# A change to a kernel

A Trainium2 kernel in Tile for eight cores. Each change is traced through the code before it is run; then its result is given, and at the end why.

## The inputs

From the reference program:

~~~python
kernel_name = 'mk_macaron_d1_jaxref_r8_72aaf0'
_drawn_inputs = setup_float32
def setup_float32(seed: int=0):
    np.random.seed(seed)
    _w = jnp.asarray
    def _L0_attn_setup():
        import jax, jax.numpy as jnp
        import numpy as np
        N_HEADS = 16
        ROPE_BASE = 10000.0
        def _rope(x):
            B, L, H, Dh = x.shape
            half = Dh // 2
            inv_freq = 1.0 / ROPE_BASE ** (jnp.arange(0, half, dtype=jnp.float32) / half)
            ang = jnp.arange(L, dtype=jnp.float32)[:, None] * inv_freq[None, :]
            cos = jnp.concatenate([jnp.cos(ang), jnp.cos(ang)], axis=-1).astype(x.dtype)
            sin = jnp.concatenate([jnp.sin(ang), jnp.sin(ang)], axis=-1).astype(x.dtype)
            cos = cos[None, :, None, :]
            sin = sin[None, :, None, :]
            x1, x2 = (x[..., :half], x[..., half:])
            rot = jnp.concatenate([-x2, x1], axis=-1)
            return x * cos + rot * sin
        key = jax.random.key(0)
        k1, k2, k3 = jax.random.split(key, 3)
        B, L, D = (2, 256, 128)
        x = jax.random.normal(k1, (B, L, D), dtype=jnp.float32)
        w_qkv = jax.random.normal(k2, (3 * D, D), dtype=jnp.float32) * D ** (-0.5)
        w_out = jax.random.normal(k3, (D, D), dtype=jnp.float32) * D ** (-0.5)
        return {'x': x, 'w_qkv': w_qkv, 'w_out': w_out}
    _L0_attn_in = _L0_attn_setup()
    def _L0_ffn_setup():
        import jax, jax.numpy as jnp
        import numpy as np
        B, S, D, E, F = (2, 256, 128, 14, 256)
        key = jax.random.key(0)
        k = jax.random.split(key, 4)
        h = jax.random.normal(k[0], (B, S, D), dtype=jnp.float32)
        router_w = jax.random.normal(k[1], (D, E), dtype=jnp.float32) * 0.02
        w1 = jax.random.uniform(k[2], (E, D, F), dtype=jnp.float32, minval=-1.0, maxval=1.0) * float(np.sqrt(6.0 / D))
        w2 = jax.random.uniform(k[3], (E, F, D), dtype=jnp.float32, minval=-1.0, maxval=1.0) * float(np.sqrt(6.0 / F))
        b1 = jnp.zeros((E, F), dtype=jnp.float32)
        b2 = jnp.zeros((E, D), dtype=jnp.float32)
        return {'h': h, 'router_w': router_w, 'w1': w1, 'b1': b1, 'w2': w2, 'b2': b2}
    _L0_ffn_in = _L0_ffn_setup()
    _d = {'L0_attn_x': _L0_attn_in['x'], 'L0_attn_w_qkv': _L0_attn_in['w_qkv'], 'L0_attn_w_out': _L0_attn_in['w_out'], 'L0_ffn_router_w': _L0_ffn_in['router_w'], 'L0_ffn_w1': _L0_ffn_in['w1'], 'L0_ffn_b1': _L0_ffn_in['b1'], 'L0_ffn_w2': _L0_ffn_in['w2'], 'L0_ffn_b2': _L0_ffn_in['b2']}
    _x0 = _d['L0_attn_x']
    _d['L0_attn_x'] = jax.random.normal(jax.random.fold_in(jax.random.key(0), 1), (4, 1024, 128), dtype=_x0.dtype)
    del _x0
    return _d
def setup_float32(seed=0):
    import zlib
    import numpy as np
    out = dict(_drawn_inputs(seed))
    spreads = {'L0_ffn_b1': (0.0, 0.711), 'L0_ffn_b2': (0.0, 0.684)}
    factors = {}
    for name, (base, spread) in spreads.items():
        noise = np.random.default_rng([zlib.crc32(name.encode()), seed]).standard_normal(out[name].shape)
        drawn = base * np.exp(spread * noise) if base else spread * noise
        out[name] = jnp.asarray(drawn.astype(out[name].dtype))
    for name, factor in factors.items():
        out[name] = (out[name] * factor).astype(out[name].dtype)
    return out
def setup_inputs():
    return {k: jnp.asarray(v).astype(jnp.bfloat16) for k, v in setup_float32(0).items()}
~~~

## The kernel

This version passes the check below.

~~~python
from functools import partial
import numpy as np
import ml_dtypes
import concourse.tile as tile
from concourse import mybir
import concourse.bass as bass
from concourse.libnrt import (
    PhysicalAddress,
    get_dma_mask_from_physical,
    logical_to_physical_core_id,
)
BF = mybir.dt.bfloat16
F32 = mybir.dt.float32
U32 = mybir.dt.uint32
AF = mybir.ActivationFunctionType
OP = mybir.AluOpType
ENG = mybir.EngineType
NE = 14
SCALE = 8.0 ** -0.5
def input_shard_spec():
    return {"L0_attn_x": (("core_a", "core_b"), "hbm", None)}
def _tables():
    p = np.arange(128)
    d = p % 8
    inv = 1.0 / 10000.0 ** (np.arange(4, dtype=np.float32) / 4.0)
    ang = np.arange(1024, dtype=np.float32)[:, None] * inv[None, :].astype(np.float32)
    perm = (4 * np.arange(128)[None, :] + np.arange(4)[:, None]).reshape(-1)
    perm = np.concatenate([perm, 512 + perm])
    c, s = np.cos(ang)[perm], np.sin(ang)[perm]
    cos = c[:, d % 4].T
    sin = s[:, d % 4].T
    tab = np.zeros((2, 128, 1024), np.float32)
    for h in range(2):
        tab[h, :, :512] = cos[:, h * 512 : h * 512 + 512]
        tab[h, :, 512:] = sin[:, h * 512 : h * 512 + 512]
    cf = np.zeros((128, 160), np.float32)
    cf[:, :14] = np.arange(14)[None, :]
    for j in range(4):
        cf[:, 14 + j] = ((p % 32) // 8 == j).astype(np.float32)
    cf[:, 18:22] = -0.5
    cf[:, 22] = np.e
    cf[:, 32:160] = np.eye(128)
    cb = np.eye(128).astype(np.float32)
    sel = np.zeros((NE, NE, 128), np.float32)
    for e in range(NE):
        sel[e, e, :] = 1.0
    bf = ml_dtypes.bfloat16
    blob = np.concatenate([cf.view(bf), cb.astype(bf)], axis=1)
    return tab.astype(bf), blob, sel.astype(bf)
def kernel(tc, ins, outs):
    nc = tc.nc
    x_in, out = ins["L0_attn_x"], outs[0]
    tab_np, cb_np, sel_np = _tables()
    tab_d = nc.inline_tensor(tab_np, name="rope_tab")
    cb_d = nc.inline_tensor(cb_np, name="const_bf16")
    sel_d = nc.inline_tensor(sel_np, name="const_sel")
    pid = nc.sync.partition_id()
    with (
        tc.sbuf_pool(name="const", bufs=1) as cp,
        tc.sbuf_pool(name="work", bufs=2) as wp,
        tc.sbuf_pool(name="probs", bufs=6) as prp,
        tc.psum_pool(name="ps", bufs=1) as pp,
    ):
        x0 = cp.tile([128, 4, 128], BF, name="x0")
        nc.sync.dma_start(out=x0[:], in_=x_in[0].rearrange("(p t) d -> p t d", t=4))
        cblob = cp.tile([128, 448], BF, name="cblob")
        nc.scalar.dma_start(out=cblob[:], in_=cb_d[:, :])
        w1 = cp.tile([128, NE, 256], BF, name="w1")
        nc.sync.dma_start(out=w1[:], in_=ins["L0_ffn_w1"][:, :, :].rearrange("e d f -> d e f"))
        rw = cp.tile([128, NE], BF, name="rw")
        nc.scalar.dma_start(out=rw[:], in_=ins["L0_ffn_router_w"][:, :])
        sel = cp.tile([NE, NE, 128], BF, name="sel")
        nc.scalar.dma_start(out=sel[:], in_=sel_d[:, :, :])
        bias = cp.tile([NE, 384], BF, name="bias")
        wq = cp.tile([128, 4, 128], BF, name="wq")
        nc.scalar.dma_start(
            out=wq[:, :3], in_=ins["L0_attn_w_qkv"][:, :].rearrange("(c p) d -> p c d", p=128)
        )
        nc.scalar.dma_start(out=wq[:, 3], in_=ins["L0_attn_w_out"][:, :])
        w2 = cp.tile([128, NE, 2, 128], BF, name="w2")
        nc.sync.dma_start(
            out=w2[:], in_=ins["L0_ffn_w2"][:, :, :].rearrange("e (p c) d -> p e c d", c=2)
        )
        tab = cp.tile([128, 1024], BF, name="tab")
        nc.sync.dma_start(
            out=tab[:], in_=tab_d[bass.ds(pid % 2, 1), :, :].rearrange("o p f -> p (o f)")
        )
        cf = cblob[:, :320].bitcast(F32)
        ident = cblob[:, 320:448]
        identf = cf[:, 32:160]
        iota = cf[:, :NE]
        neghalf = cf[:, 18:22]
        w1v = w1[:].rearrange("d e (f c) -> d e c f", c=2)
        b1v = bias[:, :256].rearrange("e (f c) -> e c f", c=2)
        b2v = bias[:, 256:]
        warm = cp.tile([128, 512], BF, name="warm")
        nc.vector.memset(warm[:], 0.0)
        def keep_warm(k, tag="acc"):
            pz = pp.tile([128, 512], F32, tag=tag, name="pz")
            for _ in range(k):
                nc.tensor.matmul(pz[:], warm[:, :128], warm[:], start=True, stop=True)
        vaug = cp.tile([128, 8, 4, 4, 32], BF, name="vaug")
        vflat = vaug[:].rearrange("p k i (w jj) c -> p k (i w) jj c", jj=2)
        nc.gpsimd.memset(vaug[:, :4], 0.0)
        nc.vector.memset(vaug[:, 4:], 0.0)
        for jj in range(2):
            nc.gpsimd.memset(vflat[:, :, :, jj, 16 * jj + 8 : 16 * jj + 9], 1.0)
        nc.gpsimd.dma_start(out=bias[:, :256], in_=ins["L0_ffn_b1"][:, :])
        nc.gpsimd.dma_start(out=bias[:, 256:], in_=ins["L0_ffn_b2"][:, :])
        wT = cp.tile([128, 6, 128], BF, name="wT")
        def prep_weights():
            pw = pp.tile([128, 4, 128], BF, tag="o", name="pw")
            for c in range(4):
                nc.tensor.transpose(pw[:, c], wq[:, c], ident)
            nc.scalar.copy(wT[:, :4], pw[:])
            for c in range(2):
                src = wT[:, c].rearrange("p (h t u) -> p h t u", t=2, u=4)
                dst = wT[:, 4 + c].rearrange("p (h t u) -> p h t u", t=2, u=4)
                nc.gpsimd.tensor_scalar(dst[:, :, 0], src[:, :, 1], -1.0, 1.0, op0=OP.mult, op1=OP.mult)
                nc.gpsimd.tensor_copy(dst[:, :, 1], src[:, :, 0])
        def layernorm(xs, T):
            st = wp.tile([128, T, 6], F32, tag=f"st{T}", name="st")
            mv = wp.tile([128, T, 2], F32, tag=f"mv{T}", name="mv")
            for t in range(T):
                nc.vector.bn_stats(st[:, t], xs[:, t])
            for t in range(T):
                nc.vector.bn_aggr(mv[:, t], st[:, t])
            ve = wp.tile([128, T], F32, tag=f"ve{T}", name="ve")
            nc.vector.tensor_scalar(ve[:], mv[:, :, 1], 1e-5, None, op0=OP.add)
            rs = wp.tile([128, T], F32, tag=f"rs{T}", name="rs")
            nc.gpsimd.tensor_tensor(rs[:], ve[:], neghalf[:, :T], op=OP.pow)
            yield
            h = wp.tile([128, T, 128], BF, tag=f"h{T}", name="h")
            for t in range(T):
                nc.vector.tensor_scalar(
                    h[:, t], xs[:, t], mv[:, t, 0:1], rs[:, t : t + 1], op0=OP.subtract, op1=OP.mult
                )
            return h
        def transposed(h, T, key):
            ps = pp.tile([128, T, 128], BF, tag="m", name="psT")
            for t in range(T):
                nc.tensor.transpose(ps[:, t], h[:, t], ident)
            hT = wp.tile([128, T * 128], BF, tag=f"hT{key}", name="hT")
            nc.vector.tensor_copy(hT[:], ps[:].rearrange("p t n -> p (t n)"))
            return hT
        def front(xs, T, use_act):
            n = T * 128
            h = yield from layernorm(xs, T)
            yield
            hT = transposed(h, T, f"f{T}")
            yield
            lg = pp.tile([128, T, 16], F32, tag="m", name="lg")
            for t in range(T):
                nc.tensor.matmul(lg[:, t, :NE], hT[:, t * 128 : t * 128 + 128], rw[:], start=True, stop=True)
            ls = wp.tile([128, T, NE], F32, tag=f"ls{T}", name="ls")
            nc.vector.tensor_copy(ls[:], lg[:, :, :NE])
            mx = wp.tile([128, T, 8], F32, tag=f"mx{T}", name="mx")
            ix = wp.tile([128, T, 8], U32, tag=f"ix{T}", name="ix")
            oh = wp.tile([128, T, NE], BF, tag=f"oh{T}", name="oh")
            for t in range(T):
                nc.vector.max(mx[:, t], ls[:, t])
            for t in range(T):
                nc.vector.max_index(ix[:, t], mx[:, t], ls[:, t])
            ixf = wp.tile([128, T], F32, tag=f"ixf{T}", name="ixf")
            nc.vector.tensor_copy(ixf[:], ix[:, :, 0])
            for t in range(T):
                nc.vector.tensor_scalar(oh[:, t], iota, ixf[:, t : t + 1], None, op0=OP.is_equal)
            yield
            po = pp.tile([NE, n], BF, tag="m", name="po")
            for t in range(T):
                nc.tensor.transpose(po[:, t * 128 : t * 128 + 128], oh[:, t], ident)
            ohT = wp.tile([NE, n], BF, tag=f"ohT{T}", name="ohT")
            nc.vector.tensor_copy(ohT[:], po[:])
            yield
            sh = wp.tile([128, T, NE], F32, tag=f"sh{T}", name="sh")
            nc.gpsimd.tensor_tensor(
                sh[:], ls[:], mx[:, :, 0:1].to_broadcast([128, T, NE]), op=OP.subtract
            )
            ex = wp.tile([128, T, NE], F32, tag=f"ex{T}", name="ex")
            if use_act:
                nc.scalar.activation(ex[:], sh[:], AF.Exp)
            else:
                nc.gpsimd.tensor_tensor(
                    ex[:], cf[:, 22:23].unsqueeze(1).to_broadcast([128, T, NE]), sh[:], op=OP.pow
                )
            return hT[:], ohT[:], ex
        def gate(ex, T):
            sm = wp.tile([128, T], F32, tag=f"sm{T}", name="sm")
            nc.vector.reduce_sum(sm[:], ex[:], axis=mybir.AxisListType.X)
            gw = wp.tile([128, T], F32, tag=f"gw{T}", name="gw")
            nc.vector.reciprocal(gw[:], sm[:])
            nc.vector.tensor_scalar(gw[:], gw[:], 0.5, None, op0=OP.mult)
            return gw
        def masks_by_dma(ohT, T):
            n = T * 128
            M = wp.tile([128, NE, n], BF, tag=f"M{T}", name="M")
            dr = tc.dram_tile([NE, n], BF)
            nc.sync.dma_start(out=dr[:, :], in_=ohT)
            nc.sync.dma_start(
                out=M[:].rearrange("p e n -> p (e n)"),
                in_=dr.rearrange("e n -> (e n)").unsqueeze(0).to_broadcast([128, NE * n]),
            )
            return M
        def moe_up(T, hT, ohT, M, hid_tag, per):
            n = T * 128
            xm = wp.tile([128, NE, n], BF, tag=f"xm{T}", name="xm")
            hid = pp.tile([128, 2, n], F32, tag=hid_tag, name="hid")
            by_pe = M is None
            if by_pe:
                M = wp.tile([128, NE, n], BF, tag=f"M{T}", name="M")
            chunks = [range(e0, min(e0 + per, NE)) for e0 in range(0, NE, per)]
            def prepare(es):
                ee = slice(es[0], es[-1] + 1)
                if by_pe:
                    pm = pp.tile([128, per, n], F32, tag="S", name="pm", bufs=2)
                    for e in es:
                        nc.tensor.matmul(pm[:, e - es[0]], sel[:, e], ohT, start=True, stop=True)
                    nc.scalar.copy(M[:, ee], pm[:, : len(es)])
                nc.vector.tensor_tensor(
                    xm[:, ee], M[:, ee], hT.unsqueeze(1).to_broadcast([128, len(es), n]), op=OP.mult
                )
            def up(es):
                for e in es:
                    for c in range(2):
                        nc.tensor.matmul(
                            hid[:, c], w1v[:, e, c], xm[:, e], start=(e == 0 and c == 0), stop=False,
                            skip_group_check=True,
                        )
            lead = 2 if by_pe else len(chunks)
            for k in range(min(lead, len(chunks))):
                prepare(chunks[k])
            if not by_pe:
                yield
            for k in range(len(chunks)):
                if k + lead < len(chunks):
                    prepare(chunks[k + lead])
                up(chunks[k])
                yield
            for c in range(2):
                nc.tensor.matmul(hid[:, c], b1v[:, c], ohT, start=False, stop=(c == 1), skip_group_check=True)
            return hid, M
        def moe_gelu(hid, T):
            g = wp.tile([128, 2, T * 128], BF, tag=f"g{T}", name="g")
            nc.scalar.activation(g[:], hid[:], AF.Gelu)
            return g
        def moe_down(xs, T, res, ohT, ex, M, g, on_act):
            n = T * 128
            gm = wp.tile([128, NE, 2, n], BF, tag=f"gm{T}", name="gm")
            po2 = pp.tile([128, n], F32, tag="o", name="po2")
            step = 2 if T == 2 else 4
            gw = None
            for e0 in range(0, NE, step):
                ne = min(step, NE - e0)
                nc.vector.tensor_tensor(
                    gm[:, e0 : e0 + ne],
                    M[:, e0 : e0 + ne].unsqueeze(2).to_broadcast([128, ne, 2, n]),
                    g[:].unsqueeze(1).to_broadcast([128, ne, 2, n]),
                    op=OP.mult,
                )
                for e in range(e0, e0 + ne):
                    for c in range(2):
                        first = e == 0 and c == 0
                        if T == 1:
                            nc.tensor.matmul(po2[:], gm[:, e, c], w2[:, e, c], start=first, stop=False)
                        else:
                            nc.tensor.matmul(po2[:], w2[:, e, c], gm[:, e, c], start=first, stop=False)
                if e0 + ne < NE:
                    yield
            gw = gate(ex, T)
            if T == 1:
                nc.tensor.matmul(po2[:], ohT, b2v, start=False, stop=True)
                nc.vector.scalar_tensor_tensor(
                    res[:, 0], po2[:], gw[:, 0:1], xs[:, 0], op0=OP.mult, op1=OP.add
                )
                return
            nc.tensor.matmul(po2[:], b2v, ohT, start=False, stop=True)
            yield
            oT = wp.tile([128, n], BF, tag=f"oT{T}", name="oT")
            if on_act:
                nc.scalar.copy(oT[:], po2[:])
            else:
                nc.vector.tensor_copy(oT[:], po2[:])
            pb = pp.tile([128, T, 128], BF, tag="m", name="pb")
            for t in range(T):
                nc.tensor.transpose(pb[:, t], oT[:, t * 128 : t * 128 + 128], ident)
            yield
            for t in range(T):
                nc.vector.scalar_tensor_tensor(
                    res[:, t], pb[:, t], gw[:, t : t + 1], xs[:, t], op0=OP.mult, op1=OP.add
                )
        def run(g):
            while True:
                try:
                    next(g)
                except StopIteration as s:
                    return s.value
        x1 = cp.tile([128, 4, 128], F32, name="x1")
        qm = cp.tile([128, 4, 512], BF, name="qm")
        kvo = [cp.tile([128, 512], BF, name=f"kvo{g}") for g in range(2)]
        kvr = [cp.tile([128, 512], BF, name=f"kvr{g}") for g in range(2)]
        def qkv(g):
            ts = slice(2 * g, 2 * g + 2)
            h2 = yield from layernorm(x1[:, ts], 2)
            hT = transposed(h2, 2, "a")
            pq = pp.tile([128, 2, 2, 256], F32, tag="S", name="pq", bufs=2)
            for rot in range(2):
                for c in range(2):
                    nc.tensor.matmul(pq[:, rot, c], wT[:, (1 - c) + 4 * rot], hT[:], start=True, stop=True)
            pv = pp.tile([128, 2, 128], F32, tag="m", name="pv")
            for t in range(2):
                nc.tensor.matmul(pv[:, t], hT[:, t * 128 : t * 128 + 128], wT[:, 2], start=True, stop=True)
            nc.scalar.copy(kvo[g][:, 256:], pv[:].rearrange("p t d -> p (t d)"))
            yield
            s = slice(g * 256, g * 256 + 256)
            cos, sin = tab[:, s], tab[:, 512 + g * 256 : 768 + g * 256]
            a = wp.tile([128, 2, 256], F32, tag="ra", name="ra")
            b = wp.tile([128, 2, 256], F32, tag="rb", name="rb")
            nc.vector.tensor_tensor(a[:], pq[:, 0], cos.unsqueeze(1).to_broadcast([128, 2, 256]), op=OP.mult)
            nc.vector.tensor_tensor(b[:], pq[:, 1], sin.unsqueeze(1).to_broadcast([128, 2, 256]), op=OP.mult)
            nc.vector.tensor_tensor(kvo[g][:, :256], a[:, 0], b[:, 0], op=OP.add)
            q = wp.tile([128, 256], BF, tag="q", name="q")
            nc.vector.tensor_tensor(q[:], a[:, 1], b[:, 1], op=OP.add)
            for j in range(4):
                nc.vector.tensor_scalar(qm[:, j, s], q[:], cf[:, 14 + j : 15 + j], None, op0=OP.mult)
        def expand_v(src, slot):
            v = src[:, 256:].rearrange("p (t iw jj d) -> p t iw jj d", t=2, iw=8, jj=2)
            for jj in range(2):
                nc.gpsimd.tensor_copy(
                    vflat[:, 2 * slot : 2 * slot + 2, :, jj, 16 * jj : 16 * jj + 8], v[:, :, :, jj]
                )
        def phys(logical):
            return PhysicalAddress.from_phys(logical_to_physical_core_id(logical))
        def hop(arm, rank):
            base = arm.logical - arm.logical % 8
            dst = phys(base + rank)
            return dst, get_dma_mask_from_physical(arm.pa.phys, dst.phys)
        def exchange(g):
            with tc.collective(
                replica_groups=[list(range(8))], shared_outs=[kvr[g][:]], sems=1, stream=f"x{g}"
            ) as cc:
                (rs,) = cc.sems
                for arm in tc.SwitchCoreId([ENG.Pool], n=128):
                    dst, mask = hop(arm, arm.logical % 8 ^ 1)
                    cc.remote_dma(
                        kvr[g][:], kvo[g][:], remote_sem=rs, pid=dst.pnc, routing_id=dst.rid,
                        dma_engine_mask=mask,
                    )
                    cc.wait_inc(rs, mask.bit_count(), acquire=[kvr[g][:]])
        def both(main, side):
            side = list(side)
            for _ in main:
                for g in list(side):
                    try:
                        next(g)
                    except StopIteration:
                        side.remove(g)
            return side
        def alternate(*gens):
            both(gens[0], gens[1:])
            for g in gens[1:]:
                run(g)
        class Result:
            def __init__(self, g):
                self.g, self.v = g, None
            def __iter__(self):
                self.v = yield from self.g
        def dummy(func):
            d = wp.tile([128, 1], F32, tag="dummy", name="dummy")
            nc.scalar.activation(d[:], cf[:, 22:23], func)
        order = tc.manual_schedule(engines={ENG.PE, ENG.Activation, ENG.DVE})
        order.__enter__()
        ts = [slice(0, 2), slice(2, 4)]
        dummy(AF.Exp)
        keep_warm(12)
        fr = [Result(front(x0[:, ts[g]], 2, True)) for g in range(2)]
        f0, f1 = (iter(f) for f in fr)
        next(f0)
        next(f1)
        next(f0)
        next(f0)
        keep_warm(3)
        next(f1)
        next(f0)
        next(f1)
        keep_warm(3)
        next(f0)
        keep_warm(2)
        next(f1)
        run(f0)
        next(f1)
        run(f1)
        dummy(AF.Gelu)
        hT0, ohT0, ex0 = fr[0].v
        hT1, ohT1, ex1 = fr[1].v
        M1 = masks_by_dma(ohT1, 2)
        hid0, M0 = run(moe_up(2, hT0, ohT0, None, "hid", 4))
        g0 = moe_gelu(hid0, 2)
        u1 = Result(moe_up(2, hT1, ohT1, M1, "acc", 2))
        i1 = iter(u1)
        for _ in range(4):
            next(i1)
        prep_weights()
        run(moe_down(x0[:, ts[0]], 2, x1[:, ts[0]], ohT0, ex0, M0, g0, True))
        def second():
            yield from i1
            hid1, _ = u1.v
            g1 = moe_gelu(hid1, 2)
            dummy(AF.Exp)
            yield from moe_down(x0[:, ts[1]], 2, x1[:, ts[1]], ohT1, ex1, M1, g1, False)
            yield from send(1)
        def send(g):
            yield from qkv(g)
            expand_v(kvo[g], 2 * g)
            exchange(g)
            expand_v(kvr[g], 2 * g + 1)
        sec = second()
        both(send(0), [sec])
        x2 = cp.tile([128, 4, 128], F32, name="x2")
        xo = cp.tile([128, 4, 128], BF, name="xo")
        kts = []
        for g in range(2):
            for src in (kvo[g], kvr[g]):
                kts += [src[:, :128], src[:, 128:256]]
        side = []
        def attention(blocks):
            pend = None
            for t0, T, done in blocks:
                QB = T * 128
                nk = 512 // QB
                qs = slice(t0 * 128, t0 * 128 + QB)
                acc = None
                for k0 in range(0, 8, nk):
                    for j in range(4):
                        pts = []
                        for ih in range(2):
                            sp = pp.tile([128, 2, nk, QB], F32, tag="S", name="sp", bufs=2)
                            for kk in range(nk):
                                for i2 in range(2):
                                    i = ih * 2 + i2
                                    r = slice(32 * i, 32 * i + 32)
                                    nc.tensor.matmul(
                                        sp[:, i2, kk], kts[k0 + kk][r], qm[r, j, qs], start=True, stop=True
                                    )
                            pt = prp.tile([128, 2, nk, QB], BF, tag="pt", name="pt")
                            nc.scalar.activation(pt[:], sp[:], AF.Exp, scale=SCALE)
                            pts.append(pt)
                            if ih == 0:
                                yield
                        if pend:
                            pend()
                        if acc is None:
                            acc = pp.tile([128, 2, QB], F32, tag="acc", name="acc")
                        pend = partial(weigh, acc, pts, k0, j, nk, t0, T, done)
                        yield
            pend()
        def weigh(acc, pts, k0, j, nk, t0, T, done):
            last = k0 + nk == 8 and j == 3
            for kk in range(nk):
                for i in range(4):
                    r = slice(32 * i, 32 * i + 32)
                    nc.tensor.matmul(
                        acc[r, j // 2], vaug[:, k0 + kk, i, j], pts[i // 2][:, i % 2, kk],
                        start=(k0 == 0 and kk == 0 and j == 0), stop=last and kk == nk - 1,
                        skip_group_check=True,
                    )
            if last:
                of = wp.tile([128, 2, T * 128], F32, tag=f"of{T}", name="of")
                nc.vector.tensor_copy(of[:], acc[:])
                side.append(chain(normalise(of, t0, T), done))
        def normalise(of, t0, T):
            for t in range(T):
                pt_ = pp.tile([128, 2, 128], F32, tag="m", name="ptT")
                for w in range(2):
                    nc.tensor.transpose(pt_[:, w], of[:, w, t * 128 : t * 128 + 128], identf)
                pt5 = pt_[:].rearrange("p w (i jj c) -> p w i jj c", i=4, jj=2)
                rc = wp.tile([128, 2, 8], F32, tag="rc", name="rc")
                nc.vector.reciprocal(rc[:], pt_[:].rearrange("p w (h c) -> p w h c", c=16)[:, :, :, 8])
                ot = wp.tile([128, 128], BF, tag="ot", name="ot")
                o5 = ot[:].rearrange("p (i w jj d) -> p i w jj d", i=4, w=2, jj=2)
                rc5 = rc[:].rearrange("p w (i jj) -> p w i jj", jj=2)
                for w in range(2):
                    nc.vector.tensor_tensor(
                        o5[:, :, w], pt5[:, w, :, :, :8],
                        rc5[:, w].unsqueeze(3).to_broadcast([128, 4, 2, 8]), op=OP.mult,
                    )
                yield
                pa = pp.tile([128, 128], BF, tag="m", name="pa")
                nc.tensor.transpose(pa[:], ot[:], ident)
                at = wp.tile([128, 128], BF, tag="at", name="at")
                nc.vector.tensor_copy(at[:], pa[:])
                yield
                pj = pp.tile([128, 128], F32, tag="m", name="pj")
                nc.tensor.matmul(pj[:], at[:], wT[:, 3], start=True, stop=True)
                nc.vector.tensor_tensor(x2[:, t0 + t], pj[:], x1[:, t0 + t], op=OP.add)
        def ffn2_up(t0, T):
            hT, ohT, ex = yield from front(x2[:, t0 : t0 + T], T, True)
            M = masks_by_dma(ohT, T)
            for _ in range(6):
                yield
            hid, _ = yield from moe_up(T, hT, ohT, M, "hid", 2 * (3 - T))
            yield
            return hid, M, ohT, ex
        def ffn2_down(t0, T, hid, M, ohT, ex):
            g = moe_gelu(hid, T)
            yield
            s = slice(t0, t0 + T)
            yield from moe_down(x2[:, s], T, xo[:, s], ohT, ex, M, g, False)
        def early():
            hid, M, ohT, ex = yield from ffn2_up(0, 2)
            yield from ffn2_down(0, 2, hid, M, ohT, ex)
            yield
            gather(0)
        def last():
            hT, ohT, ex = yield from front(x2[:, 3:4], 1, False)
            hid, M = yield from moe_up(1, hT, ohT, None, "acc", 8)
            g = moe_gelu(hid, 1)
            yield
            yield from moe_down(x2[:, 3:4], 1, xo[:, 3:4], ohT, ex, M, g, False)
        def chain(*gens):
            for g in gens:
                yield from g
        allx = [cp.tile([128, 7, 256], BF, name=f"allx{p}") for p in range(2)]
        outv = out[:, :, :].rearrange("b (h p t) d -> p (b h) (t d)", h=2, t=4)
        def gather(p):
            xof = xo[:, 2 * p : 2 * p + 2].rearrange("p t d -> p (t d)")
            cols = slice(256 * p, 256 * p + 256)
            with tc.collective(
                replica_groups=[list(range(8))], shared_outs=[allx[p][:]], sems=1, stream=f"gather{p}"
            ) as cc:
                (rs,) = cc.sems
                for arm in tc.SwitchCoreId([ENG.Pool], n=128):
                    rank = arm.logical % 8
                    if rank != 0:
                        dst, mask = hop(arm, 0)
                        cc.remote_dma(
                            allx[p][:, rank - 1], xof, remote_sem=rs, pid=dst.pnc, routing_id=dst.rid,
                            dma_engine_mask=mask,
                        )
                    else:
                        cc.wait_entry_barrier(synchronizes=[])
                        base = arm.logical
                        tot = 0
                        for r in range(1, 8):
                            tot += get_dma_mask_from_physical(phys(base + r).phys, arm.pa.phys).bit_count()
                        cc.wait_inc(rs, tot, acquire=[allx[p][:]])
            if p == 0:
                nc.gpsimd.dma_start(out=outv[:, 0, cols], in_=xof)
                nc.gpsimd.dma_start(out=outv[:, 1:8, cols], in_=allx[p][:])
            else:
                nc.sync.dma_start(out=outv[:, 0, cols], in_=xof)
                nc.sync.dma_start(out=outv[:, 1:5, cols], in_=allx[p][:, :4])
                nc.scalar.dma_start(out=outv[:, 5:8, cols], in_=allx[p][:, 4:])
        for p in range(2):
            nc.gpsimd.memset(allx[p][:], 0.0)
        mid = Result(ffn2_up(2, 1))
        side.append(sec)
        for _ in attention([(0, 2, early()), (2, 1, iter(mid)), (3, 1, last())]):
            for g in list(side):
                try:
                    next(g)
                except StopIteration:
                    side.remove(g)
        end = side.pop()
        for g in side:
            run(g)
        alternate(end, ffn2_down(2, 1, *mid.v))
        order.__exit__(None, None, None)
        gather(1)
~~~

## The check

Each version is built for the chip and then run in the instruction-level simulator with its race detector on. The run must end, and the outputs must be finite and agree with the reference within bounds. A version can fail by a data race, a semaphore race, a deadlock, NaN or inf, wrong values, a read of memory that it has not written, or a refusal by the build. The simulator fills memory that was never written with NaN and refuses most reads of bytes that still belong to an earlier tile. Tile gives a tile its slot at its first write; tiles of one tag take their slots in the order in which the code first writes them, while other ready work may be reordered; a deadlock over slots is found when the kernel is built.

## Change 1, to the kernel above

~~~diff
--- before.py
+++ after.py
@@ -103,8 +103,6 @@
         vflat = vaug[:].rearrange("p k i (w jj) c -> p k (i w) jj c", jj=2)
         nc.gpsimd.memset(vaug[:, :4], 0.0)
         nc.vector.memset(vaug[:, 4:], 0.0)
-        for jj in range(2):
-            nc.gpsimd.memset(vflat[:, :, :, jj, 16 * jj + 8 : 16 * jj + 9], 1.0)
         nc.gpsimd.dma_start(out=bias[:, :256], in_=ins["L0_ffn_b1"][:, :])
         nc.gpsimd.dma_start(out=bias[:, 256:], in_=ins["L0_ffn_b2"][:, :])
         wT = cp.tile([128, 6, 128], BF, name="wT")
@@ -235,7 +233,7 @@
                 if k + lead < len(chunks):
                     prepare(chunks[k + lead])
                 up(chunks[k])
-                yield
+                yield 1
             for c in range(2):
                 nc.tensor.matmul(hid[:, c], b1v[:, c], ohT, start=False, stop=(c == 1), skip_group_check=True)
             return hid, M
@@ -265,7 +263,7 @@
                         else:
                             nc.tensor.matmul(po2[:], w2[:, e, c], gm[:, e, c], start=first, stop=False)
                 if e0 + ne < NE:
-                    yield
+                    yield 1
             gw = gate(ex, T)
             if T == 1:
                 nc.tensor.matmul(po2[:], ohT, b2v, start=False, stop=True)
@@ -274,7 +272,7 @@
                 )
                 return
             nc.tensor.matmul(po2[:], b2v, ohT, start=False, stop=True)
-            yield
+            yield 1
             oT = wp.tile([128, n], BF, tag=f"oT{T}", name="oT")
             if on_act:
                 nc.scalar.copy(oT[:], po2[:])
@@ -283,7 +281,6 @@
             pb = pp.tile([128, T, 128], BF, tag="m", name="pb")
             for t in range(T):
                 nc.tensor.transpose(pb[:, t], oT[:, t * 128 : t * 128 + 128], ident)
-            yield
             for t in range(T):
                 nc.vector.scalar_tensor_tensor(
                     res[:, t], pb[:, t], gw[:, t : t + 1], xs[:, t], op0=OP.mult, op1=OP.add
@@ -371,18 +368,21 @@
         order.__enter__()
         ts = [slice(0, 2), slice(2, 4)]
         dummy(AF.Exp)
-        keep_warm(12)
+        keep_warm(9)
         fr = [Result(front(x0[:, ts[g]], 2, True)) for g in range(2)]
         f0, f1 = (iter(f) for f in fr)
         next(f0)
         next(f1)
+        for jj in range(2):
+            nc.vector.memset(vflat[:, :, :, jj, 16 * jj + 8 : 16 * jj + 9], 1.0)
         next(f0)
         next(f0)
         keep_warm(3)
         next(f1)
         next(f0)
+        keep_warm(1)
         next(f1)
-        keep_warm(3)
+        keep_warm(2)
         next(f0)
         keep_warm(2)
         next(f1)
@@ -422,6 +422,7 @@
             for src in (kvo[g], kvr[g]):
                 kts += [src[:, :128], src[:, 128:256]]
         side = []
+        load = [0]
         def attention(blocks):
             pend = None
             for t0, T, done in blocks:
@@ -434,6 +435,11 @@
                         pts = []
                         for ih in range(2):
                             sp = pp.tile([128, 2, nk, QB], F32, tag="S", name="sp", bufs=2)
+                            if load[0] < 1:
+                                nc.tensor.matmul(
+                                    sp[:, 0].rearrange("p k q -> p (k q)"), warm[:, :128], warm[:],
+                                    start=True, stop=True, skip_group_check=True,
+                                )
                             for kk in range(nk):
                                 for i2 in range(2):
                                     i = ih * 2 + i2
@@ -516,6 +522,8 @@
             g = moe_gelu(hid, 1)
             yield
             yield from moe_down(x2[:, 3:4], 1, xo[:, 3:4], ohT, ex, M, g, False)
+        def down_mid():
+            yield from ffn2_down(2, 1, *mid.v)
         def chain(*gens):
             for g in gens:
                 yield from g
@@ -550,19 +558,21 @@
                 nc.sync.dma_start(out=outv[:, 0, cols], in_=xof)
                 nc.sync.dma_start(out=outv[:, 1:5, cols], in_=allx[p][:, :4])
                 nc.scalar.dma_start(out=outv[:, 5:8, cols], in_=allx[p][:, 4:])
-        for p in range(2):
-            nc.gpsimd.memset(allx[p][:], 0.0)
+        def blank():
+            for p in range(2):
+                nc.vector.memset(allx[p][:], 0.0)
+                yield
         mid = Result(ffn2_up(2, 1))
-        side.append(sec)
+        side += [sec, blank()]
         for _ in attention([(0, 2, early()), (2, 1, iter(mid)), (3, 1, last())]):
+            load[0] = 0
             for g in list(side):
-                try:
-                    next(g)
-                except StopIteration:
-                    side.remove(g)
+                if load[0] < 1:
+                    try:
+                        load[0] += next(g) or 0
+                    except StopIteration:
+                        side.remove(g)
         end = side.pop()
-        for g in side:
-            run(g)
-        alternate(end, ffn2_down(2, 1, *mid.v))
+        alternate(end, chain(*side, down_mid()))
         order.__exit__(None, None, None)
         gather(1)
~~~

### Trace

1. Hunks in order.
- The Pool memsets of 1.0 into `vflat` columns 8 and 24 go away.
- `yield` becomes `yield 1` in `moe_up`, and twice in `moe_down`.
- The yield between the `pb` transposes (tag "m") and their read goes away.
- `keep_warm` counts change (tag "acc"), and the 1.0 memsets reappear on DVE after `next(f1)`.
- `load = [0]` is new; a zero matmul into `sp[:, 0]` (tag "S") runs when it is below 1.
- `down_mid` delays reading `mid.v`.
- `blank()` zeroes `allx` on DVE instead of Pool, as a side generator.
- The side loop stops after a step that yields 1; the tail interleaves `end` with the remaining side work and `down_mid`.

2. Ones columns. Does something read or overwrite columns 8 and 24 before or after the DVE write? `vaug[:, :4]` is zeroed by Pool and `vaug[:, 4:]` by DVE, both written earlier in the code, so the new memset has write-after-write edges to both, which Tile orders with semaphores. `expand_v` writes columns 0..7 and 16..23 only. The first reader is `weigh`, long after. DVE waits for a Pool memset that waits for nothing; Pool's `rs` waits for DVE's `ve`, traced before the new memset. No cycle. A bf16 memset in SBUF is legal on DVE.

3. Warm matmul. `sp` is [128, 2, nk, QB] with nk*QB = 512, so 4 KiB, two banks. `sp[:, 0]` flattens to 512 fp32, exactly one bank; the moving operand has 512 columns. `warm` was memset at the start. Do zeros survive in scores? For block 0, i2=0 writes kk=0 (256 columns) and kk=1 (256 columns), both `start=True`; for T=1, four times 128. All 512 columns are overwritten with `start=True`, and `sp[:, 1]` is untouched. The values are the real scores.

4. Could the warm matmul (all 128 rows) and the 32-row matmul on rows `r` write the bank at once? The Trainium skill's PSUM page forbids different row tiles in one bank at one time. The warm matmul occupies all four row groups, including the one that the following matmul for i=0 or i=2 needs, so the two are not disjoint row tiles running side by side. The TensorE page has matmuls starting and completing in program order, so the score lands second. Within `sp[:, 0]` only one 32-row group is used per tile (i = 0, or i = 2). The earlier tile of the slot has been read before the slot is released, and the new first writer takes that wait. A small doubt remains about how strictly the checker treats a full-height tile next to a short one, but overlap of row groups closes it on the machine.

5. Does attention outrun `sec`? With T=2 nk=2, so `k0=4` first reads `kvo[1]` after 16 yields. `sec` is first in `side` and `load` is reset each pass, so it steps every pass. Its yields: 4 left from `i1`, 6 + 1 in `moe_down`, 2 in `qkv`: 13, and it ends at next 14. `both(send(0), [sec])` uses two. So `kvo[1]` and the exchange are traced by pass 12, before pass 16. Written first.

6. `blank()` against `gather`. `sec` yields 1 on passes 1..9, starving `blank`. Pass 10 (layernorm) and pass 11 (`qkv`) yield None, and `blank` writes `allx[0]` and `allx[1]` there. `gather(0)` lies far later. The remote writes land in `shared_outs=[allx[p][:]]`, with the local memset traced before the collective; that edge now crosses from DVE to Pool rather than staying on Pool, and Tile tracks it through the tile's access history. Ranks other than 0 read the memset zeros in their output DMA, so nothing unwritten is read.

7. Run the side schedule. Attention yields 32 + 16 + 16 = 64 times. `early` is appended before yield 34, `mid` before yield 50, `last` after yield 64. `early` yields: 4 (normalise), 5 (front), 6 waits, 1, then 7 ones (y17..y23), y24, y25, 6 ones (y26..y31), y32 one, y33. Passes 34..49 give y1..y16. Passes 50..56 give ones, so `mid` is skipped. Passes 57 and 58 give None, so `mid` takes m1, m2. Passes 59..64 give y26..y31. At the end `side = [early, mid, last]`, and `pop()` returns `last`.

8. Does the tail deadlock on tag "o" (one slot), held by `po2` across yields? `last` yields: l1, l2 (normalise), l3..l7 (front), l8, l9 (two chunks, of 8 and 6), l10, then `po2` is opened in l11 and closed in step 14. The chain steps: c1 is y32, c2 copies `oT` and finishes the `pb` reads, c3 traces `gather(0)` and continues with m3; c13 is m13. `mid` needs m14..m19 more before `down_mid`. So early's `po2` closes at c2, last's is open only from l11 to step 14, and mid's opens after `last` is finished. The three never overlap. DVE and PE queue order gives no cycle.

9. Other one-slot tags. "hid": early's is read by Gelu at y25; mid's first write is at m15. "acc": attention's last `acc` is copied to `of` in the last `pend()`; `last` writes its `hid` there in l8. "m": every tile (`psT`, `lg`, `po`, `pv`, `ptT`, `pa`, `pj`) is written and read inside one step, and the removed yield now makes `pb` the same. "S": `pm` comes after the final `sp` has been read.

10. Two-slot work tags. `M1`, `ex1`, `hTf1`, `ohT1` and `gm1` each have exactly two users, `mid` and `last`, so interleaving them needs two slots and has two. `at` and `ot` are held across one yield by at most `mid` and `last` together. T=2 tags: `sec` ended at pass 12, `early` starts at 34.

11. Python details. `next(g) or 0` accepts None; `yield from` forwards the 1s through `Result` and `chain`; `both` ignores values. `down_mid` reads `mid.v` only after `mid` in the chain has returned, since `Result.__iter__` sets it at its end. `run` on an exhausted chain returns at once.

12. Startup. `keep_warm(1)` takes "acc", whose only earlier users are other unread `pz` tiles; no holder is open there.

13. Forecast: no step leads to a failure. The riskiest new access is the zero matmul into `sp[:, 0]`, closed by the `start=True` score matmuls that cover all 512 columns in PE order. The tail's reordering of `po2` is closed by the count in step 8. The version should pass.

Verdict before the run: it passes the check (chance of passing: 85 in 100).

### Result

The version passed the check.

## Why change 1 passed

A near version deadlocked:

~~~text
concourse.bass_interp.DeadlockException: Deadlock detected!
Tile pj_2288 (needed by I-2289, InstMatmult from kernel.py::500) is waiting for a slot of tag 'm' of pool 'ps' (bufs=1); all of that tag's slots are held by pb_2285.
If the tiles on a line above must be live at the same time, raise bufs= for their tag or give some of them another tag.
Core 0, ins I-2290, InstTensorTensor from kernel.py::501 deadlocked waiting for instruction I-2289, InstMatmult from kernel.py::500 to complete in instruction I-2290
Core 0, ins I-2293, InstBNStats from kernel.py::123 deadlocked waiting for instruction I-2290, InstTensorTensor from kernel.py::501 to complete in instruction I-2293
[cut]
~~~

From that version to this one:

~~~diff
--- before.py
+++ after.py
@@ -282,5 +282,4 @@
             for t in range(T):
                 nc.tensor.transpose(pb[:, t], oT[:, t * 128 : t * 128 + 128], ident)
-            yield
             for t in range(T):
                 nc.vector.scalar_tensor_tensor(
~~~

The easiest place to break is tag "m" of pool "ps", which has one slot. In `moe_down`, the tile `pb` is written by the transposes `nc.tensor.transpose(pb[:, t], ...)` and read by `scalar_tensor_tensor`. The near version keeps a `yield` between them, so another generator can trace its own "m" tile while `pb` still has a read to come.

The message shows that case: `pj_2288` waits for a slot of tag 'm' "held by pb_2285". The matmul into `pj` in `normalise` is traced ahead of the reads that would free `pb`. Under `tc.manual_schedule(engines={ENG.PE, ENG.Activation, ENG.DVE})`, the DVE add that reads `pj` likely stands before `pb`'s reads on DVE, so the slot is never released: the add waits for the matmul, the matmul for the slot.

The tail makes this reachable. `alternate(end, chain(*side, down_mid()))` steps `last`, still in `normalise`, between steps of `early`, still in `moe_down`. By the count of yields, `early` stops after the `pb` transposes and `last` next traces `pj`.

With the `yield` removed, `pb` is written and read inside one generator step, so no other "m" tile can be traced in between. Every other "m" user also ends its tile's reads before its next yield.

On a chip. No chip run of this version is shown, and a pass in the simulator leaves that open.

The trace in hindsight. The forecast was right, and step 9 decided it: "every tile ... is written and read inside one step, and the removed yield now makes `pb` the same". It gave this one line, although it is the change's main risk; step 13 ranked the zero matmul riskiest instead.

Step 7 holds in "Passes 57 and 58 give None, so `mid` takes m1, m2": `early` yields y24 and y25 there, both None, `blank` ended at pass 12, and normalise for T=1 yields twice. The other counts of step 7 recompute to the same values. A slip is in step 9, which lists "S" among the one-slot tags although its tiles are made with `bufs=2`; its conclusion is unaffected.

Step 4 left a doubt about how the checker treats a full-height tile beside a 32-row one; the pass settles it for the checker only. Step 12 is brief but holds: `acc` tiles there are all `pz`.

To carry over. When a change interleaves generators that share a one-slot tag under a manual engine order, check that each tile of that tag gets its last read before the next yield, or, where it is held across a yield, count the steps to see that no other generator traces a tile of that tag there.
